# A change to a kernel

A Trainium2 kernel in raw Bass. Each change is traced through the code before it is run; then its result is given, and at the end why.

## The inputs

The reference program's inputs, by name, type and shape:

~~~text
x: float32 [1250, 1024]
src: int32 [20000]
dst: int32 [20000]
L0_gnn_W: float32 [4, 1024, 256]
L0_gnn_a_l: float32 [4, 256]
L0_gnn_a_r: float32 [4, 256]
L0_ffn_rail_maker: float32 [4, 64, 16, 16]
L0_ffn_rail_up_proj: float32 [4, 64, 64, 16]
L0_ffn_w_cproj: float32 [1024, 16384]
L1_gnn_W: float32 [1024, 1024]
L1_gnn_b: float32 [1024]
L1_ffn_w1s: float32 [1024, 256]
L1_ffn_w2s: float32 [1024, 256]
L1_ffn_w3s: float32 [256, 1024]
L1_ffn_W1: float32 [8, 1024, 256]
L1_ffn_W2: float32 [8, 1024, 256]
L1_ffn_W3: float32 [8, 256, 1024]
L1_ffn_Wg: float32 [1024, 8]
~~~

## The kernel

This version passes the check below. Parts that the changes do not touch are left out, as marked.

~~~python
from contextlib import ExitStack
import concourse.bass as bass
from concourse import mybir
F32 = mybir.dt.float32
F32R = mybir.dt.float32r
F16 = mybir.dt.float16
I32 = mybir.dt.int32
U16 = mybir.dt.uint16
ALU = mybir.AluOpType
ACT = mybir.ActivationFunctionType
AX = mybir.AxisListType
NODES = 1250
# ... lines 13 to 15 left out
P = 125
TILES = NODES // P
# ... lines 18 to 22 left out
BANK = 512
# ... lines 24 to 26 left out
PAIRS = RAILS // 2
EXPERTS = 8
INTER = 256
SLOT = 128
SLOTS = (NODES - EXPERTS) // SLOT + EXPERTS
# ... lines 32 to 69 left out
def opening(nc, ident, room, counts, ct, cnt, deg, indeg, X_all, x, w, a_l, a_r, z_d, el, er, src, dst, maker, up, combs, scales, spare, eps):
# ... lines 71 to 73 left out
    with ExitStack() as ctx:
# ... lines 75 to 87 left out
        begin, before = c.sb("begin", [TILES, 1], F32), c.sb("before", [TILES, TILES], F32)
# ... lines 89 to 116 left out
        ps_t = c.ps("ps_t", [128, 3, BANK])
# ... lines 118 to 130 left out
        x_turned, xt_set, z_sum, z_set = c.sem("x_turned"), c.sem("xt_set"), c.sem("z_sum"), c.sem("z_set")
# ... lines 132 to 139 left out
        with nc.Block() as block:
            @block.sync
            def _(sp):
# ... lines 143 to 147 left out
                sp.dma_start(up_c, up.rearrange("(o r) j h k -> (r j) o (h k)", r=8)).then_inc(weights_in, 16)
# ... lines 149 to 168 left out
            def _(pool):
                nc.gpsimd.memset(ident[:], 0.0).then_inc(ident_zero, 1)
                pool.wait_ge(ident_zero, 1)
                nc.gpsimd.affine_select(out=ident[:], in_=ident[:], compare_op=ALU.not_equal, fill=1.0, base=0,
# ... lines 173 to 196 left out
            def _(dve):
# ... lines 198 to 275 left out
                def comb_scales():
# ... lines 277 to 284 left out
                    nc.vector.tensor_scalar(scales["gelu"][:], two[:].bitcast(F32), 2.0 ** -COMB_UP / XN_UP, None, ALU.mult)
# ... lines 286 to 343 left out
            def _(pe):
                def turn(t):
                    pe.wait_ge(xn_set, t + 1)
                    if t >= 1:
                        pe.wait_ge(tu_ready, t)
                    for k in range(KT):
                        mm = nc.tensor.transpose(ps_t[:, k // 4, (k % 4) * 128:(k % 4) * 128 + P], xn[:, k * 128:(k + 1) * 128],
                                                 ident[0:P, 0:P])
                    mm.then_inc(x_turned, 1)
                def combine():
                    pe.wait_ge(spread_set, 2)
                    for o in range(OCTETS):
                        if o >= 3:
                            pe.wait_ge(comb_set, o - 2)
                        for h in range(HEADS):
                            mm = nc.tensor.matmul(ps_t[:, o % 3, h * 128:(h + 1) * 128],
# ... lines 360 to 374 left out
                nc.tensor.transpose(ps_z[0:2 * GROUPS, 0, 0:P], ends[:], ident[0:P, 0:P]).then_inc(ends_turned, 1)
                pe.wait_ge(ends_set, 1)
                nc.tensor.transpose(ps_z[0:TILES, 1, 0:2 * GROUPS], ends_col[:, 0:1].broadcast_to((2 * GROUPS, TILES)),
                                    ident[0:2 * GROUPS, 0:2 * GROUPS]).then_inc(ends_out, 1)
# ... lines 379 to 382 left out
                for t in range(TILES):
# ... lines 384 to 398 left out
                    if t == 0:
                        combine()
                        pe.wait_ge(comb_set, OCTETS)
                        turn(0)
                    pe.wait_ge(xt_set, t + 1)
                    half_z(t, 0)
                    pe.wait_ge(f_ready, t + 1)
                    for j in range(TILES):
                        mm = nc.tensor.transpose(ps_t[0:P, j // 4, (j % 4) * P:(j % 4 + 1) * P],
                                                 count_f[:, j * P:(j + 1) * P], ident[0:P, 0:P])
                    mm.then_inc(turned, 1)
                    half_z(t, 1)
                    if t + 1 < TILES:
                        turn(t + 1)
            @block.scalar
            def _(act):
# ... lines 415 to 417 left out
                def x_copy(t):
# ... lines 419 to 421 left out
                    for h in range(2):
                        cp = nc.scalar.copy(xt[t % 2][:, 4 * h:4 * h + 4, :],
                                            ps_t[:, h, :].rearrange("p (k f) -> p k f", f=128)[:, :, 0:P])
                    cp.then_inc(xt_set, 1)
                def z_copy(t, half):
# ... lines 427 to 430 left out
                    nc.scalar.copy(z[:, half * BANK:(half + 1) * BANK], ps_z[:, half, :]).then_inc(z_set, 1)
# ... lines 432 to 443 left out
                for t in range(TILES):
# ... lines 445 to 449 left out
                    if t == 0:
                        for o in range(OCTETS):
                            act.wait_ge(comb_sum, o + 1)
                            nc.scalar.copy(comb[:, o, :], ps_t[:, o % 3, :]).then_inc(comb_set, 1)
# ... lines 454 to 462 left out
                    for a, b in ((0, 4), (4, 8), (8, TILES)):
                        cp = nc.scalar.copy(ct[:, a:b, t * P:(t + 1) * P], ps_t[0:P, a // 4, 0:(b - a) * P]
# ... lines 465 to 473 left out
def attention(nc, X, ident, ct, cnt, z_d, el, er, deg, dis, stat_parts, spare, mean_var, std, rstd, eps):
# ... lines 475 to 480 left out
    with ExitStack() as ctx:
# ... lines 482 to 493 left out
        with ExitStack() as inner:
# ... lines 495 to 498 left out
            with nc.Block() as block:
# ... lines 500 to 532 left out
                def _(act):
                    def take_rows(n, row, h):
                        act.wait_ge(rows_turned, n + 1)
                        for a, w in ((0, 4), (4, 4), (8, TILES - 8)):
                            cp = nc.scalar.copy(row[:, h, a * P:(a + w) * P], ps_row[n % 2][0:P, a // 4, 0:w * P])
# ... lines 538 to 554 left out
                def _(pe):
                    def spread(n, col, h):
                        if n >= 2:
                            pe.wait_ge(rows_set, n - 1)
                        for t in range(TILES):
                            mm = nc.tensor.transpose(ps_row[n % 2][:, t // 4, (t % 4) * P:(t % 4 + 1) * P],
                                                     col[:, t, h:h + 1].broadcast_to((P, 128)), ident[0:P, 0:P])
# ... lines 562 to 577 left out
        def bank(g, d):
            return (g * HALF_T + d) % BANKS
        with nc.Block() as block:
            @block.vector
            def _(dve):
# ... lines 583 to 596 left out
                def take(g):
                    h, half = g // 2, g % 2
                    dve.wait_ge(used, (g + 1) * TILES)
                    a = bank(g, 0)
# ... lines 601 to 611 left out
                    for d in range(HALF_T):
                        b = bank(g, d)
# ... lines 614 to 667 left out
            def _(pe):
                pe.wait_ge(ones_set, 1)
                for m, (h, half, s) in enumerate(body):
# ... lines 671 to 674 left out
                    for d in range(HALF_T):
# ... lines 676 to 678 left out
                        mm = nc.tensor.matmul(ps_o[:, bank(g, d), 0:ZW], wt[m % DEEP][:, d * P:(d + 1) * P],
                                              zh[:, h, s, :], start=(s == 0), stop=(s == TILES - 1))
                    mm.then_inc(used, 1)
def rails(nc, X, mean_var, rstd, ident, combs, scales, cproj, stat_parts, w_land, row, next_scales, w_next, bias, std, eps, rooms, xt_d):
# ... lines 683 to 687 left out
    UNITS = PAIRS // 2
# ... lines 689 to 696 left out
    PARTS = ((0, 0, 2), (2, 4, 5), (0, 2, 4))
    TOP = {"b12": 0, "b11": 1, "b22": 2, "b21": 3}
    END = UNITS - 1
# ... lines 700 to 703 left out
    A_TURN = (0, 1, 0, 1, 2, 3, 2, 3)
    W_TURN = (0, 1, 2, 3, 2, 3, 4, 5)
    with ExitStack() as ctx:
# ... lines 707 to 770 left out
        with nc.Block() as block:
            @block.sync
            def _(sp):
# ... lines 774 to 817 left out
                def body(u, left):
# ... lines 819 to 832 left out
                    if left == 1:
                        sp.wait_ge(xs_in[0], 128 * UNITS - 64)
                        sp.wait_ge(xs_in[1], 128 * UNITS)
# ... lines 836 to 873 left out
            def _(act):
                def x_hi(t):
# ... lines 876 to 878 left out
                    nc.scalar.copy(by_four(stage[t % STAGES]["hi"]), turned(t)).then_inc(xt_hi_set, 1)
# ... lines 880 to 888 left out
                def gelu(name, j, before, room, junk_of):
                    bank, lo, hi = PARTS[j]
                    act.wait_ge(h_sum, before + j + 1)
                    if j == 0 and room is not None:
                        act.wait_ge(a_lo_set, room)
                    if j == 0 and junk_of is not None:
                        act.wait_ge(summed, junk_of)
                    if hi - lo == 2:
                        source = ps[:, 5 + bank:7 + bank, 0:2 * W].rearrange("p a (h f) -> p a h f", h=2)
                        to = raw[name][:, :, lo * P:hi * P].rearrange("p (a h) f -> p a h f", a=2)
                    else:
                        source = ps[:, 5 + bank, 0:HEADS * P].rearrange("p (h f) -> p h f", h=HEADS)
                        to = raw[name][:, :, lo * P:hi * P]
                    nc.scalar.activation(to, source, ACT.Gelu, scale=scales["gelu"][:, 0:1]).then_inc(gelu_set[name], 1)
# ... lines 903 to 926 left out
                def end_a_hi(p):
                    n, turn = 7 * END + p, 7 * END + A_TURN[p]
# ... lines 929 to 959 left out
                gelu("a11", 0, 0, None, None)
                gelu("a11", 1, 0, None, None)
                x_hi(TILES - 1)
                a_hi(0, 0, 0, 0)
                gelu("a11", 2, 0, None, None)
                a_hi(0, 0, 0, 1)
                w_hi(0, 1, 0)
                for j in range(3):
                    gelu("a21", j, 3, None, None)
                def body(u, b, left):
                    for q in range(7):
                        if q < 6:
                            a_hi(u, q + 1, b, 0)
                            a_hi(u, q + 1, b, 1)
                            if isinstance(u, int) and u == 0 and q == 0:
                                for j in range(3):
                                    gelu("a22", j, 6, None, None)
# ... lines 977 to 987 left out
                        if q == 1:
                            for j in range(3):
                                gelu("a12", j, 12 * u + 9, 14 * u + 2, 4 * u + 4)
                        if q == 2:
                            w_sum("b12", u + 1, "a21", 14 * u + 8)
                        if q == 4:
                            for j in range(3):
                                gelu("a21", j, 12 * u + 12, 14 * u + 8, 4 * u + 5)
                            w_sum("b11", u + 1, "a22", 14 * u + 12)
                        if q == 5:
                            for j in range(3):
                                gelu("a11", j, 12 * u + 15, 14 * u + 14, None)
                            w_sum("b22", u + 1, "a22", 14 * u + 12)
                        if q == 6:
                            for j in range(3):
                                gelu("a22", j, 12 * u + 18, 14 * u + 12, 4 * u + 7)
# ... lines 1004 to 1008 left out
                for j in range(3):
                    gelu("a12", j, 12 * END + 9, 14 * END + 2, 4 * END + 4)
# ... lines 1011 to 1019 left out
            def _(dve):
# ... lines 1021 to 1061 left out
                def end_a_lo(p):
                    part, turn = hid[(p + 1) % 2], 7 * END + A_TURN[p]
                    for piece in range(2):
                        dve.wait_ge(a_hi_set, 2 * turn + piece + 1)
# ... lines 1066 to 1293 left out
            def _(pe):
                pe.sem_inc(acc_sum, 10)
                def turn(t):
                    pe.wait_ge(xn_set, t + 1)
                    if t == 4:
                        pe.wait_ge(xt_lo_set, 1)
                    if t >= HALF_T:
                        pe.wait_ge(xt_lo_set, max(HALF_T, t - 1))
                    for k in range(KT):
                        mm = nc.tensor.transpose(ps[:, turn_bank(t) + k // 4, (k % 4) * P:(k % 4 + 1) * P],
                                                 xn[t % 2][:, k * 128:(k + 1) * 128], ident[0:P, 0:P])
                    mm.then_inc(xt_turned, 1)
                def hidden(name, j, before, turns):
                    pair, half = BLOCK[name]
                    bank, lo, hi = PARTS[j]
# ... lines 1309 to 1313 left out
                    for h in range(HEADS):
                        at = 5 + bank + (h // 2 if hi - lo == 2 else 0)
# ... lines 1316 to 1347 left out
                for t in range(TILES - 1):
                    turn(t)
# ... lines 1350 to 1352 left out
                turn(TILES - 1)
# ... lines 1354 to 1396 left out
def graph_layer(nc, X, mean_var, rstd, ident, w_part, row, scales, counts, dis, indeg, combs, stat_parts, std, eps, own_w1g, own_w2, Wg, w1s, w2s):
# ... lines 1398 to 1400 left out
    with ExitStack() as ctx:
# ... lines 1402 to 1440 left out
        with nc.Block() as block:
            @block.sync
            def _(sp):
# ... lines 1444 to 1448 left out
                sp.dma_start(own_w1g[:, :, INTER:INTER + EXPERTS], Wg.rearrange("(k p) f -> p k f", p=128)).then_inc(shared_in, 16)
                sp.dma_start(own_w1g[:, :, 0:INTER], w1s.rearrange("(k p) f -> p k f", p=128)).then_inc(shared_in, 16)
# ... lines 1451 to 1470 left out
            def _(act):
                def x_hi(t):
# ... lines 1473 to 1475 left out
                    for a in range(2):
                        cp_ = nc.scalar.copy(xt[t % 2]["hi"][:, 4 * a:4 * a + 4, :], ps_x[a][:, :, 0:P])
                    cp_.then_inc(xt_hi_set, 1)
                def count_hi(j):
# ... lines 1480 to 1482 left out
                    nc.scalar.copy(cp[j % RING][:], cnt[j % RING][:]).then_inc(c_hi_set, 1)
                def big_high():
                    act.wait_ge(big_set, 1)
                    nc.scalar.copy(big_hi[:], big[:]).then_inc(big_hi_set, 1)
                def pick_copy(half):
                    act.wait_ge(picked, half + 1)
                    nc.scalar.copy(h_pick[:, half, :], ps_x[half][0:PICKS].rearrange("p a f -> p (a f)")).then_inc(h_pick_set, 1)
# ... lines 1490 to 1515 left out
            def _(dve):
# ... lines 1517 to 1574 left out
                nc.vector.tensor_copy(own[:], ident[0:P, 0:P]).then_inc(own_set, 1)
# ... lines 1576 to 1631 left out
            def _(pe):
                def turn(t):
                    pe.wait_ge(xn_set, t + 1)
                    if t >= 1:
                        pe.wait_ge(xt_lo_set, t)
                    for k in range(KT):
                        mm = nc.tensor.transpose(ps_x[k // 4][:, k % 4, 0:P], xn[t % 2][:, k * 128:(k + 1) * 128],
                                                 ident[0:P, 0:P])
                    mm.then_inc(turned, 1)
                turn(0)
                for t in range(TILES):
                    pe.wait_ge(xt_lo_set, t + 1)
                    if t + 1 < TILES:
                        turn(t + 1)
# ... lines 1646 to 1687 left out
                    nc.tensor.matmul(ps_z[(TILES + j) % 3][:, half * BANK:(half + 1) * BANK], big_lo[:, j * P:(j + 1) * P],
                                     h_pick[:, half, :], start=False, stop=True).then_inc(summed, 1)
                for j in range(TILES):
                    pe.wait_ge(c_hi_set, j + 1)
                    aggregate(j, 0)
                    if j == 0:
                        pick_out(0)
                        aggregate(0, 1)
                        pick_out(1)
                        pe.wait_ge(big_lo_set, 1)
                        add_low(0, 0)
                        continue
                    if j == 1:
                        add_low(0, 1)
                    add_low(j, 0)
                    aggregate(j, 1)
                    add_low(j, 1)
def experts(nc, X, mean_var, rstd, ident, own_w1g, own_w2, w3s, W1, W2, W3, xn_d, out):
    TE = [P, TILES, EXPERTS]
    RING = 3
    XN = 3
    with ExitStack() as ctx:
        c = Core(nc, ctx, "ffn")
        logits = c.sb("logits", TE, F32)
        tokens, slot_expert = c.sb("tokens", [SLOT, SLOTS], I32), c.sb("slot_expert", [1, SLOTS], I32)
        xn = [c.sb(f"xn{k}", [P, DIM], F32) for k in range(XN)]
        xt = [c.sb(f"xt{k}", [128, KT, SLOT], F32) for k in range(2)]
        own_w3 = c.sb("own_w3", [128, 2, DIM], F32)
        w12 = [c.sb(f"w12_{k}", [128, KT, 2 * INTER], F32) for k in range(RING)]
        w3 = [c.sb(f"w3_{k}", [128, 2, DIM], F32) for k in range(RING)]
        gelu_f = [c.sb(f"gelu{k}", [SLOT, INTER], F32) for k in range(2)]
        gate_f = [c.sb(f"gate{k}", [SLOT, INTER], F32) for k in range(2)]
        own_gt = c.sb("own_gt", [128, TILES, 2, P], F32)
        gt = [c.sb(f"gt{k}", [128, 2, SLOT], F32) for k in range(2)]
        xg = [c.sb(f"xg{k}", [SLOT, DIM], F32) for k in range(2)]
        res = [c.sb(f"res{k}", [SLOT, DIM], F32) for k in range(2)]
        best, best_key = c.sb("best", [P, TILES], F32), c.sb("best_key", [P, TILES], F32)
        rank_i, rank = c.sb("rank_i", TE, I32), c.sb("rank", TE, F32)
        is_best, key, hot = c.sb("is_best", TE, F32), c.sb("key", TE, F32), c.sb("hot", TE, F32)
        upper, ones = c.sb("upper", [P, P], F32), c.sb("ones", [P, P], F32)
        cum = c.sb("cum", [P, TILES + 1, EXPERTS], F32)
        level_i, level = c.sb("level_i", [P, EXPERTS, TILES], I32), c.sb("level", [P, EXPERTS, TILES], F32)
        above = c.sb("above", [P, EXPERTS, TILES], F32)
        slots, upto, base = [c.sb(n, [P, EXPERTS], F32) for n in ("slots", "upto", "base")]
        order_i, order = c.sb("order_i", [P, EXPERTS, EXPERTS], I32), c.sb("order", [P, EXPERTS, EXPERTS], F32)
        counted = c.sb("counted", [P, EXPERTS, EXPERTS], F32)
        place1, place2, place3 = c.sb("place1", TE, F32), c.sb("place2", TE, F32), c.sb("place3", TE, F32)
        pos, pos_i = c.sb("pos", [P, TILES], F32), c.sb("pos_i", [P, TILES], I32)
        slot_i, slot = c.sb("slot_i", [1, SLOTS, EXPERTS], I32), c.sb("slot", [1, SLOTS, EXPERTS], F32)
        past = c.sb("past", [1, SLOTS, EXPERTS], F32)
        of_slot = c.sb("of_slot", [1, SLOTS], F32)
        node_i, node1 = c.sb("node_i", [P, TILES], I32), c.sb("node1", [P, TILES], F32)
        lane_i, lane = c.sb("lane_i", [P, SLOT], I32), c.sb("lane", [P, SLOT], F32)
        first_i, first = c.sb("first_i", [P, SLOTS], I32), c.sb("first", [P, SLOTS], F32)
        low_i, high_i = c.sb("low_i", [P, TILES], I32), c.sb("high_i", [P, TILES], I32)
        low, high = c.sb("low", [P, TILES], F32), c.sb("high", [P, TILES], F32)
        in_lane, in_slot = c.sb("in_lane", [P, TILES, SLOT], F32), c.sb("in_slot", [P, TILES, SLOTS], F32)
        put = c.sb("put", [P, TILES, SLOTS], F32)
        nobody, token_f = c.sb("nobody", [SLOT, SLOTS], F32), c.sb("token_f", [SLOT, SLOTS], F32)
# ... lines 1747 to 1752 stand in the diff
        xn_set, xn_stored = c.sem("xn_set"), [c.sem(f"xn_stored{k}") for k in range(XN)]
        turned, xt_set, up_sum = c.sem("turned"), c.sem("xt_set"), c.sem("up_sum")
        gelu_set, logits_set, gate_set = c.sem("gelu_set"), c.sem("logits_set"), c.sem("gate_set")
        g_turned, gt_set, y_sum, y_taken = c.sem("g_turned"), c.sem("gt_set"), c.sem("y_sum"), c.sem("y_taken")
        xs_stored = [c.sem(f"xs_stored{k}") for k in range(TILES)]
        blank, xg_in = c.sem("blank"), [c.sem(f"xg_in{k}") for k in range(2)]
        out_stored = [c.sem(f"out_stored{k}") for k in range(2)]
        made, upper_set, step, hot_set, ranked = [c.sem(n) for n in ("made", "upper_set", "step", "hot_set", "ranked")]
        put_set, slot_set = c.sem("put_set"), c.sem("slot_set")
        placed, tokens_set = c.sem("placed"), c.sem("tokens_set")
        UNITS = TILES + SLOTS
        with nc.Block() as block:
            @block.sync
            def _(sp):
                sp.dma_start(own_w3[:], w3s.rearrange("(k p) f -> p k f", p=128)).then_inc(own_in, 16)
                for t in range(TILES):
                    sp.wait_ge(xn_set, t + 1)
                    rows_to(sp, xn_d[t * P:(t + 1) * P, :], xn[t % XN][:], xn_stored[t % XN])
                sp.wait_ge(slot_set, 1)
                sources = [w.rearrange("e (k p) f -> e p k f", p=128) for w in (W1, W2, W3)]
                def load(s):
                    r = s % RING
                    which = sp.value_load(slot_expert[0:1, s:s + 1], min_val=0, max_val=EXPERTS - 1)
                    if s >= RING:
                        sp.wait_ge(up_sum, TILES + s - RING + 1)
                    sp.dma_start(w12[r][:, :, 0:INTER], sources[0][which]).then_inc(up_in[r], 16)
                    sp.dma_start(w12[r][:, :, INTER:2 * INTER], sources[1][which]).then_inc(up_in[r], 16)
                    if s >= RING:
                        sp.wait_ge(y_sum, 2 * (TILES + s - RING) + 2)
                    sp.dma_start(w3[r][:], sources[2][which]).then_inc(down_in[r], 16)
                for s in range(SLOTS):
                    load(s)
            @block.gpsimd
            def _(pool):
                nc.gpsimd.iota(rank_i[:], [[0, TILES], [-1, EXPERTS]], base=EXPERTS, channel_multiplier=0).then_inc(made, 1)
                nc.gpsimd.iota(level_i[:], [[0, EXPERTS], [SLOT, TILES]], base=0, channel_multiplier=0).then_inc(made, 1)
                nc.gpsimd.iota(order_i[:], [[-1, EXPERTS], [1, EXPERTS]], base=0, channel_multiplier=0).then_inc(made, 1)
                nc.gpsimd.iota(slot_i[:], [[1, SLOTS], [0, EXPERTS]], base=0, channel_multiplier=0).then_inc(made, 1)
                nc.gpsimd.iota(node_i[:], [[P, TILES]], base=1, channel_multiplier=1).then_inc(made, 1)
                nc.gpsimd.iota(lane_i[:], [[1, SLOT]], base=0, channel_multiplier=0).then_inc(made, 1)
                nc.gpsimd.iota(first_i[:], [[SLOT, SLOTS]], base=0, channel_multiplier=0).then_inc(made, 1)
                nc.gpsimd.memset(ones[:], 1.0).then_inc(made, 1)
                pool.wait_ge(made, 8)
                nc.gpsimd.affine_select(out=upper[:], in_=ones[:], compare_op=ALU.is_gt, fill=0.0, base=0,
                                        pattern=[[1, P]], channel_multiplier=-1).then_inc(upper_set, 1)
                for b in range(2):
                    nc.gpsimd.memset(xg[b][:], 0.0).then_inc(blank, 1)
                pool.wait_ge(blank, 2)
                for k in range(XN):
                    pool.wait_ge(xn_stored[k], 32 * ((TILES - 1 - k) // XN + 1))
                pool.wait_ge(tokens_set, 1)
                def gather(s):
                    if s >= 2:
                        pool.wait_ge(turned, 2 * (TILES + s - 2) + 2)
                    nc.gpsimd.indirect_dma_start(out=xg[s % 2][:], out_offset=None, in_=xn_d,
                                                 in_offset=bass.IndirectOffsetOnAxis(ap=tokens[:, s:s + 1], axis=0),
                                                 bounds_check=NODES - 1, oob_is_err=False).then_inc(xg_in[s % 2], 16)
                def scatter(s):
                    pool.wait_ge(y_taken, 2 * (TILES + s) + 2)
                    nc.gpsimd.indirect_dma_start(out=out, out_offset=bass.IndirectOffsetOnAxis(ap=tokens[:, s:s + 1], axis=0),
                                                 in_=res[s % 2][:], in_offset=None, bounds_check=NODES - 1,
                                                 oob_is_err=False, compute_op=ALU.add).then_inc(out_stored[s % 2], 16)
                gather(0)
                gather(1)
                for t in range(TILES):
                    pool.wait_ge(xs_stored[t], 32)
                gather(2)
                for s in range(SLOTS):
                    if s + 3 < SLOTS:
                        gather(s + 3)
                    scatter(s)
                for b in range(2):
                    pool.wait_ge(out_stored[b], 16 * ((SLOTS - 1 - b) // 2 + 1))
            @block.scalar
            def _(act):
                def x_copy(u):
                    n = P if u < TILES else SLOT
                    for h in range(2):
                        act.wait_ge(turned, 2 * u + h + 1)
                        if u >= 2:
                            act.wait_ge(up_sum, u - 1)
                        nc.scalar.copy(xt[u % 2][:, 4 * h:4 * h + 4, 0:n], ps_t[h][:, :, 0:n]).then_inc(xt_set, 1)
                def gelu(u):
                    n = P if u < TILES else SLOT
                    act.wait_ge(up_sum, u + 1)
                    if u >= 2:
                        act.wait_ge(gate_set, u - 1)
                    nc.scalar.activation(gelu_f[u % 2][0:n, :], ps_a[u % 2][0:n, 0:INTER], ACT.Gelu).then_inc(gelu_set, 1)
# ... lines 1841 to 1859 stand in the diff
                for t in range(TILES):
                    store(t)
                x_copy(TILES)
                gelu(TILES)
                x_copy(TILES + 1)
                for u in range(TILES, UNITS):
                    g_copy(u)
                    if u + 1 < UNITS:
                        gelu(u + 1)
                    if u + 2 < UNITS:
                        x_copy(u + 2)
            @block.vector
            def _(dve):
                n = [0]
                def chain(ins):
                    n[0] += 1
                    ins.then_inc(step, 1)
                    dve.wait_ge(step, n[0])
                def bc(a, shape, axis):
                    return a.unsqueeze(axis).broadcast_to(shape)
                def normalise(t):
                    if t >= XN:
                        dve.wait_ge(turned, 2 * (t - XN) + 2)
                        dve.wait_ge(xn_stored[t % XN], 32 * (t // XN))
                    nc.vector.tensor_scalar(xn[t % XN][:], X[:, t, :], mean_var[:, t, 0:1], rstd[:, t:t + 1],
                                            ALU.subtract, ALU.mult).then_inc(xn_set, 1)
                def gate(u):
                    m = P if u < TILES else SLOT
                    dve.wait_ge(gelu_set, u + 1)
                    if u < TILES:
                        nc.vector.tensor_copy(logits[:, u, :], ps_a[u % 2][0:P, INTER:INTER + EXPERTS]).then_inc(logits_set, 1)
                    if u >= 2:
                        dve.wait_ge(g_turned, u - 1)
                    nc.vector.tensor_tensor(gate_f[u % 2][0:m, :], gelu_f[u % 2][0:m, :], ps_b[u % 2][0:m, 0:INTER],
                                            ALU.mult).then_inc(gate_set, 1)
                def own_out(t):
                    for h in range(2):
                        cols = slice(h * BANK, (h + 1) * BANK)
                        dve.wait_ge(y_sum, 2 * t + h + 1)
                        nc.vector.tensor_tensor(X[:, t, cols], ps_y[0:P, h, :], X[:, t, cols], ALU.add).then_inc(y_taken, 1)
                def slot_out(s):
                    u = TILES + s
                    if s >= 2:
                        dve.wait_ge(out_stored[s % 2], 16 * ((s - 2) // 2 + 1))
                    for h in range(2):
                        cols = slice(h * BANK, (h + 1) * BANK)
                        dve.wait_ge(y_sum, 2 * u + h + 1)
                        nc.vector.tensor_copy(res[s % 2][:, cols], ps_y[:, h, :]).then_inc(y_taken, 1)
                normalise(0)
                normalise(1)
                normalise(2)
                dve.wait_ge(made, 8)
                for a, b in ((rank, rank_i), (level, level_i), (order, order_i), (node1, node_i), (lane, lane_i), (first, first_i)):
                    nc.vector.tensor_copy(a[:], b[:])
                nc.vector.tensor_copy(slot[:], slot_i[:])
                chain(nc.vector.memset(cum[:, 0, :], 0.0))
                for u in range(TILES):
                    gate(u)
                    if u + 3 < TILES:
                        normalise(u + 3)
                dve.wait_ge(logits_set, TILES)
                chain(nc.vector.tensor_reduce(best[:], logits[:], AX.X, ALU.max))
                chain(nc.vector.tensor_tensor(is_best[:], logits[:], bc(best[:], TE, 2), ALU.is_equal))
                chain(nc.vector.tensor_tensor(key[:], is_best[:], rank[:], ALU.mult))
                chain(nc.vector.tensor_reduce(best_key[:], key[:], AX.X, ALU.max))
                nc.vector.tensor_tensor(hot[:], key[:], bc(best_key[:], TE, 2), ALU.is_equal).then_inc(hot_set, 1)
                own_out(0)
                dve.wait_ge(ranked, 1)
                all_of = ps_b[0][0:P, 0:TILES * EXPERTS].rearrange("p (t e) -> p t e", e=EXPERTS)
                rank_of = ps_a[0][0:P, 0:TILES * EXPERTS].rearrange("p (t e) -> p t e", e=EXPERTS)
                for t in range(TILES):
                    chain(nc.vector.tensor_tensor(cum[:, t + 1, :], cum[:, t, :], all_of[:, t, :], ALU.add))
                chain(nc.vector.tensor_tensor(above[:], level[:], bc(cum[:, TILES, :], [P, EXPERTS, TILES], 2), ALU.is_lt))
                chain(nc.vector.tensor_reduce(slots[:], above[:], AX.X, ALU.add))
                chain(nc.vector.scalar_tensor_tensor(counted[:], order[:], 0.0, bc(slots[:], [P, EXPERTS, EXPERTS], 1),
                                                     ALU.is_le, ALU.mult))
                chain(nc.vector.tensor_reduce(upto[:], counted[:], AX.X, ALU.add))
                chain(nc.vector.tensor_tensor(past[:], slot[:], bc(upto[0:1, :], [1, SLOTS, EXPERTS], 1), ALU.is_ge))
                chain(nc.vector.tensor_reduce(of_slot[:], past[:], AX.X, ALU.add))
                nc.vector.tensor_scalar(slot_expert[:], of_slot[:], float(EXPERTS - 1), None, ALU.min).then_inc(slot_set, 1)
                own_out(1)
                chain(nc.vector.tensor_tensor(base[:], upto[:], slots[:], ALU.subtract))
                chain(nc.vector.tensor_tensor(place1[:], cum[:, 0:TILES, :], rank_of, ALU.add))
                chain(nc.vector.scalar_tensor_tensor(place2[:], bc(base[:], TE, 1), float(SLOT), place1[:], ALU.mult, ALU.add))
                chain(nc.vector.tensor_tensor(place3[:], place2[:], hot[:], ALU.mult))
                chain(nc.vector.tensor_reduce(pos[:], place3[:], AX.X, ALU.add))
                chain(nc.vector.tensor_copy(pos_i[:], pos[:]))
                nc.vector.tensor_scalar(low_i[:], pos_i[:], SLOT - 1, None, ALU.bitwise_and)
                chain(nc.vector.tensor_scalar(high_i[:], pos_i[:], 4096 - SLOT, None, ALU.bitwise_and))
                nc.vector.tensor_copy(high[:], high_i[:])
                chain(nc.vector.tensor_copy(low[:], low_i[:]))
                chain(nc.vector.tensor_tensor(in_slot[:], bc(first[:], [P, TILES, SLOTS], 1), bc(high[:], [P, TILES, SLOTS], 2),
                                              ALU.is_equal))
                nc.vector.tensor_tensor(put[:], in_slot[:], bc(node1[:], [P, TILES, SLOTS], 2), ALU.mult)
                nc.vector.tensor_tensor(in_lane[:], bc(lane[:], [P, TILES, SLOT], 1), bc(low[:], [P, TILES, SLOT], 2),
                                        ALU.is_equal).then_inc(put_set, 1)
                own_out(2)
                dve.wait_ge(placed, 1)
                chain(nc.vector.tensor_scalar(nobody[:], ps_a[1][:, 0:SLOTS], 0.0, float(2 * NODES), ALU.is_equal, ALU.mult))
                chain(nc.vector.scalar_tensor_tensor(token_f[:], ps_a[1][:, 0:SLOTS], -1.0, nobody[:], ALU.add, ALU.add))
                nc.vector.tensor_copy(tokens[:], token_f[:]).then_inc(tokens_set, 1)
                for t in range(3, TILES):
                    own_out(t)
                gate(TILES)
                for s in range(SLOTS):
                    if s + 1 < SLOTS:
                        gate(TILES + s + 1)
# ... lines 1967 to 1973 stand in the diff
                    else:
# ... lines 1975 to 1982 stand in the diff
                        for k in range(4):
                            mm = nc.tensor.transpose(ps_t[h][:, k, 0:m], x[0:m, (4 * h + k) * 128:(4 * h + k + 1) * 128],
                                                     ident[0:m, 0:m])
                        mm.then_inc(turned, 1)
                def up(u):
# ... lines 1988 to 1993 stand in the diff
                    else:
                        m, s = SLOT, u - TILES
                        pe.wait_ge(up_in[s % RING], 32 * (s // RING + 1))
                        wa, wb = w12[s % RING][:, :, 0:INTER], w12[s % RING][:, :, INTER:2 * INTER]
                    na = INTER + EXPERTS if u < TILES else INTER
                    for k in range(KT):
                        pe.wait_ge(xt_set, 2 * u + k // 4 + 1)
                        nc.tensor.matmul(ps_a[b][0:m, 0:na], xt[b][:, k, 0:m], wa[:, k, :], start=(k == 0), stop=(k == KT - 1))
# ... lines 2002 to 2015 stand in the diff
                    pe.wait_ge(gt_set, u + 1)
                    if u < TILES:
                        g, w = own_gt[:, u], own_w3
                        if u == 0:
                            pe.wait_ge(own_in, 16)
                    else:
                        s = u - TILES
                        g, w = gt[u % 2], w3[s % RING]
                        pe.wait_ge(down_in[s % RING], 16 * (s // RING + 1))
                    for h in range(2):
                        if u >= 1:
                            pe.wait_ge(y_taken, 2 * (u - 1) + h + 1)
                        for k in range(2):
# ... lines 2029 to 2045 stand in the diff
                down(1)
                down(2)
                pe.wait_ge(put_set, 1)
                for t in range(TILES):
                    mm = nc.tensor.matmul(ps_a[1][:, 0:SLOTS], in_lane[:, t, :], put[:, t, :], start=(t == 0), stop=(t == TILES - 1))
# ... lines 2051 to 2065 stand in the diff
    def scratch(name, shape, dt=F32):
        return nc.dram_tensor(name, shape, dt, kind="Internal").ap()
    counts = scratch("counts", (NODES, NODES), U16)
    z_d = scratch("z_d", (NODES, DIM))
    xn_d = scratch("xn_d", (NODES, DIM))
    xt_d = scratch("xt_d", (2, 128, TILES, RAILS // 8 * P), F16)
    with ExitStack() as ctx:
        keep = Core(nc, ctx, "keep")
        X_all = keep.sb("X", [128, TILES, DIM], F32)
        X = X_all[0:P]
        ident = keep.sb("ident", [128, 128], F32)
        mean_var, rstd = keep.sb("mean_var", [P, TILES, 2], F32), keep.sb("rstd", [P, TILES], F32)
        el, er = keep.sb("el", [P, TILES, HEADS], F32), keep.sb("er", [P, TILES, HEADS], F32)
        dis = keep.sb("dis", [P, TILES], F32)
        stat_parts = keep.sb("stat_parts", [P, TILES, 2, 6], F32)
        scales = {n: keep.sb(f"scale_{n}", [128, 1], F32) for n in ("gelu", "hidden", "out")}
        deg, indeg = keep.sb("deg", [P, TILES], F32), keep.sb("indeg", [P, TILES], F32)
        std, eps = keep.sb("std", [P, TILES], F32), keep.sb("eps", [P, 1], F32)
        spare = [keep.sb("own_w1g", [128, KT * (INTER + EXPERTS)], F32), keep.sb("own_w2", [128, KT * INTER], F32)]
        own_w1g, own_w2 = [room[:].rearrange("p (k f) -> p k f", k=KT) for room in spare]
        early = ctx.enter_context(ExitStack())
        c = Core(nc, early, "early")
        combs = {n: c.sb(f"comb_{n}", [128, RAILS // 8, HEADS, 128], F16) for n in ("hi", "lo")}
        with ExitStack() as counting:
            c = Core(nc, counting, "counts")
            room = c.sb("room", [128, 2 * TILES * NODES], U16)
            ct, cnt = [room[0:P, k * TILES * NODES:(k + 1) * TILES * NODES].rearrange("p (t d) -> p t d", t=TILES) for k in range(2)]
            opening(nc, ident, room, counts, ct, cnt, deg, indeg, X_all, x, W0, a_l, a_r, z_d, el, er, src, dst, maker, up, combs, scales, spare, eps)
            attention(nc, X, ident, ct, cnt, z_d, el, er, deg, dis, stat_parts, spare, mean_var, std, rstd, eps)
        recycle(nc)
        c = Core(nc, early, "carried")
        w_land = [c.sb(f"w_land{k}", [128, HEADS, DIM], F32) for k in range(2)]
        w_part = {n: w_land[k][:].rearrange("p k d -> p (k d)").bitcast(F16).rearrange("p (k d) -> p k d", k=KT)
                  for k, n in enumerate(("hi", "lo"))}
        row = c.sb("row", [128, DIM], F32)
        next_scales = {n: c.sb(n, [128, 1], I32 if n.endswith("up") else F32) for n in ("w_up", "w_down", "h_up", "h_down")}
        rails(nc, X, mean_var, rstd, ident, combs, scales, cproj, stat_parts, w_land, row, next_scales, W1g, b1g, std, eps, spare, xt_d)
        graph_layer(nc, X, mean_var, rstd, ident, w_part, row, next_scales, counts, dis, indeg, combs, stat_parts, std, eps, own_w1g, own_w2, Wg, w1s, w2s)
        early.close()
        recycle(nc)
        experts(nc, X, mean_var, rstd, ident, own_w1g, own_w2, w3s, W1, W2, W3, xn_d, out)
def kernel(x, src, dst, L0_gnn_W, L0_gnn_a_l, L0_gnn_a_r, L0_ffn_rail_maker, L0_ffn_rail_up_proj, L0_ffn_w_cproj,
           L1_gnn_W, L1_gnn_b, L1_ffn_w1s, L1_ffn_w2s, L1_ffn_w3s, L1_ffn_W1, L1_ffn_W2, L1_ffn_W3, L1_ffn_Wg):
    import numpy as np
    import concourse.bacc as bacc
    from concourse.bass_utils import run_bass_kernel_spmd
    laid = {
        "x": np.asarray(x),
        "src": np.asarray(src).reshape(CHUNKS, P).T,
        "dst": np.asarray(dst).reshape(CHUNKS, P).T,
        "W0": np.asarray(L0_gnn_W).transpose(1, 0, 2).reshape(DIM, DIM),
        "a_l": np.asarray(L0_gnn_a_l).reshape(DIM),
        "a_r": np.asarray(L0_gnn_a_r).reshape(DIM),
        "maker": np.asarray(L0_ffn_rail_maker).transpose(1, 3, 0, 2),
        "up": np.asarray(L0_ffn_rail_up_proj).transpose(1, 3, 0, 2),
        "cproj": np.asarray(L0_ffn_w_cproj).T,
        "W1g": np.asarray(L1_gnn_W).T,
        "b1g": np.asarray(L1_gnn_b),
        "w1s": np.asarray(L1_ffn_w1s), "w2s": np.asarray(L1_ffn_w2s), "w3s": np.asarray(L1_ffn_w3s),
# ... lines 2125 to 2135 left out
~~~

## The check

Each version is built for the chip and then run in the instruction-level simulator with its race detector on. The run must end, and the outputs must be finite and agree with the reference within bounds. A version can fail by a data race, a semaphore race, a deadlock, NaN or inf, wrong values, a read of memory that it has not written, or a refusal by the build. The simulator fills memory that was never written with NaN and refuses most reads of bytes that still belong to an earlier tile.

## Change 1, to the kernel above

~~~diff
--- before.py
+++ after.py
@@ -1747,6 +1747,7 @@
         ps_t = [c.ps(f"ps_t{k}", [128, 4, 128]) for k in range(2)]
         ps_a = [c.ps(f"ps_a{k}", [SLOT, BANK]) for k in range(2)]
         ps_b = [c.ps(f"ps_b{k}", [SLOT, BANK]) for k in range(2)]
+        ps_g = [bank[:, INTER:2 * INTER].rearrange("p (k f) -> p k f", f=128) for bank in ps_b]
         ps_y = c.ps("ps_y", [SLOT, 2, BANK])
         own_in = c.sem("own_in")
         up_in, down_in = [c.sem(f"up_in{k}") for k in range(RING)], [c.sem(f"down_in{k}") for k in range(RING)]
@@ -1841,19 +1842,19 @@
                 def g_copy(u):
                     act.wait_ge(g_turned, u + 1)
                     if u < TILES:
-                        nc.scalar.copy(own_gt[:, u], ps_t[0][:, 0:2, 0:P]).then_inc(gt_set, 1)
+                        nc.scalar.copy(own_gt[:, u], ps_g[u % 2][:, :, 0:P]).then_inc(gt_set, 1)
                     else:
                         if u >= TILES + 2:
                             act.wait_ge(y_sum, 2 * (u - 2) + 2)
-                        nc.scalar.copy(gt[u % 2][:], ps_t[0][:, 0:2, :]).then_inc(gt_set, 1)
+                        nc.scalar.copy(gt[u % 2][:], ps_g[u % 2]).then_inc(gt_set, 1)
                 def store(t):
                     act.wait_ge(y_taken, 2 * t + 2)
                     rows_to(act, out[t * P:(t + 1) * P, :], X[:, t, :], xs_stored[t])
                 x_copy(0)
                 for u in range(TILES):
+                    gelu(u)
                     if u + 1 < TILES:
                         x_copy(u + 1)
-                    gelu(u)
                     if u >= 1:
                         g_copy(u - 1)
                 g_copy(TILES - 1)
@@ -1967,7 +1968,7 @@
                     slot_out(s)
             @block.tensor
             def _(pe):
-                def turn(u, g_done):
+                def turn(u):
                     if u < TILES:
                         pe.wait_ge(xn_set, u + 1)
                         x, m = xn[u % XN], P
@@ -1975,8 +1976,6 @@
                         s = u - TILES
                         pe.wait_ge(xg_in[s % 2], 16 * (s // 2 + 1))
                         x, m = xg[s % 2], SLOT
-                    if g_done:
-                        pe.wait_ge(gt_set, g_done)
                     for h in range(2):
                         if u >= 1:
                             pe.wait_ge(xt_set, 2 * (u - 1) + h + 1)
@@ -1988,6 +1987,7 @@
                     b = u % 2
                     if u >= 2:
                         pe.wait_ge(gate_set, u - 1)
+                        pe.wait_ge(gt_set, u - 1)
                     if u < TILES:
                         m = P
                         wa, wb = own_w1g, own_w2
@@ -2002,14 +2002,14 @@
                         mm = nc.tensor.matmul(ps_b[b][0:m, 0:INTER], xt[b][:, k, 0:m], wb[:, k, :], start=(k == 0),
                                               stop=(k == KT - 1))
                     mm.then_inc(up_sum, 1)
-                def gate_turn(u, x_done):
+                def gate_turn(u):
                     m = P if u < TILES else SLOT
                     pe.wait_ge(gate_set, u + 1)
-                    pe.wait_ge(xt_set, x_done)
-                    if u >= 1:
-                        pe.wait_ge(gt_set, u)
+                    if u >= 2:
+                        pe.wait_ge(gt_set, u - 1)
                     for k in range(2):
-                        mm = nc.tensor.transpose(ps_t[0][:, k, 0:m], gate_f[u % 2][0:m, k * 128:(k + 1) * 128], ident[0:m, 0:m])
+                        mm = nc.tensor.transpose(ps_g[u % 2][:, k, 0:m], gate_f[u % 2][0:m, k * 128:(k + 1) * 128],
+                                                 ident[0:m, 0:m])
                     mm.then_inc(g_turned, 1)
                 def down(u):
                     m = P if u < TILES else SLOT
@@ -2029,17 +2029,18 @@
                             mm = nc.tensor.matmul(ps_y[0:m, h, :], g[:, k, :], w[:, k, h * BANK:(h + 1) * BANK], start=(k == 0),
                                                   stop=(k == 1))
                         mm.then_inc(y_sum, 1)
-                turn(0, 0)
+                turn(0)
                 for u in range(TILES):
+                    up(u)
                     if u + 1 < TILES:
-                        turn(u + 1, max(u - 1, 0))
-                    up(u)
+                        turn(u + 1)
                     if u >= 1:
-                        gate_turn(u - 1, 2 * min(u + 2, TILES))
+                        gate_turn(u - 1)
                 down(0)
-                gate_turn(TILES - 1, 2 * TILES)
+                gate_turn(TILES - 1)
                 pe.wait_ge(hot_set, 1)
                 pe.wait_ge(upper_set, 1)
+                pe.wait_ge(gt_set, TILES - 1)
                 flat = hot[:].rearrange("p t e -> p (t e)")
                 nc.tensor.matmul(ps_a[0][0:P, 0:TILES * EXPERTS], upper[:], flat, start=True, stop=True)
                 nc.tensor.matmul(ps_b[0][0:P, 0:TILES * EXPERTS], ones[:], flat, start=True, stop=True).then_inc(ranked, 1)
@@ -2051,15 +2052,15 @@
                 mm.then_inc(placed, 1)
                 for t in range(3, TILES):
                     down(t)
-                turn(TILES, TILES)
+                turn(TILES)
                 up(TILES)
-                turn(TILES + 1, TILES)
+                turn(TILES + 1)
                 for u in range(TILES, UNITS):
-                    gate_turn(u, 2 * min(u + 2, UNITS))
+                    gate_turn(u)
                     if u + 1 < UNITS:
                         up(u + 1)
                     if u + 2 < UNITS:
-                        turn(u + 2, u + 1)
+                        turn(u + 2)
                     down(u)
 def program(nc, out, x, src, dst, W0, a_l, a_r, maker, up, cproj, W1g, b1g, w1s, w2s, w3s, W1, W2, W3, Wg):
     Core.spent.clear()
~~~

### Trace

1. The hunks in diff order.
 - 1747: `ps_g`, a view of columns 256:512 of each `ps_b` bank as [128, 2, 128].
 - 1841: `g_copy` reads `ps_g[u % 2]` instead of `ps_t[0]`; ACT runs `gelu(u)` before `x_copy(u + 1)`.
 - 1967/1975: `turn` loses `g_done` and its `gt_set` wait.
 - 1987: `up` gains `gt_set >= u - 1` for u >= 2.
 - 2002: `gate_turn` loses the `xt_set` wait, its `gt_set` wait weakens from u to u - 1, and its target moves to `ps_g[u % 2]`.
 - 2029: the PE loop becomes up, turn, gate_turn; `gt_set >= TILES - 1` is added before the ranking matmuls.
 - 2051: the calls in the slot phase change arguments only.

2. Shapes and operands. `ps_b` is [128, 512] fp32, one 2 KiB bank. Columns 256:512 split into k = 2, f = 128. `gate_turn` with m = 125 writes `[:, k, 0:125]` from `gate_f[0:125, 128 columns]`, so 128 x 125 with `ident[0:125, 0:125]`. The copy to `own_gt[:, u]`, [128, 2, 125], reads exactly those columns. For slots m = 128 and all of [128, 2, 128] is written before `gt[u % 2][:]` takes it. ScalarE may read PSUM and TensorE may write it. No space is added, since `ps_g` is a view. `up` writes only 0:256 of `ps_b` (`0:INTER`), so the two uses hold disjoint columns.

3. Do the written-bits suffer from sharing? The Trainium skill's PSUM page says `first_mm` clears the bits of the whole bank but not its data. The danger is a transpose landing between two matmuls of `up`'s k loop in the same bank. PE issues in program order, and each `up` is eight uninterrupted pairs, `start` at k = 0 and `stop` at k = 7. `gate_turn(u)` follows the whole of `up(u)` and, through `gate_set >= u + 1`, DVE's read of its result. The second transpose clears the bits of the first but leaves its values. No accumulation is broken.

4. Who may touch bank `ps_b[u % 2]` at the same time? That page also makes any two engines in one bank and quadrant a collision, even at disjoint columns, so each pair needs a wait.
 - DVE `gate(u)` reads 0:256, then increments `gate_set` to u + 1; `gate_turn(u)` waits for that. Closed.
 - ACT `g_copy(u)` reads after `g_turned >= u + 1`. The next PE write to the bank is `up(u + 2)`, which waits `gt_set >= u + 1`, the increment of `g_copy(u)`. For u = 0, `up(2)` waits for 1; for u = 7, `up(9)` waits for 8.
 - DVE `gate(u + 2)` reads the bank only after `gelu_set >= u + 3`, which follows `up_sum`, which follows that `gt_set` wait. So ACT and DVE never meet there.
 - PE in the other bank: `gate_turn(u - 1)` stands after `up(u)`, whose bank has the other parity.

5. The ranking matmuls. `ones` writes `ps_b[0]`, last used by unit 8. `g_copy(8)` raises `gt_set` to 9, and the new wait asks for TILES - 1 = 9. `g_copy(9)` may still run, but in `ps_b[1]`. `ps_a[0]` was read by gelu(8) and gate(8), both before `hot_set`. DVE reads `all_of` and `rank_of` before `put_set`; `up(10)`, the next writer of both banks, stands behind PE's `put_set` wait. `ps_a[1]`, read for the tokens, is rewritten by `up(11)`, after `turn(10)` waited for `xg_in[0]`, whose gather waited for `tokens_set`. All covered.

6. The waits removed with `g_done` and `x_done`. They guarded `ps_t[0]` between x and gate transposes. After the change only `turn` writes `ps_t`. `turn(u)` half 0 waits `xt_set >= 2(u-1)+1`, the read of `ps_t[0]` by `x_copy(u - 1)`; half 1 waits for 2(u-1)+2. At u = 1 these are 1 and 2, at u = 26, 51 and 52. Did the removed waits protect SBUF too? `xt[u % 2]` is guarded by `up_sum >= u - 1` in `x_copy`; `gate_f[u % 2]` by DVE's `g_turned >= u - 1`; `gelu_f` by `gate_set >= u - 1`; `gt` by `y_sum >= 2(u-2)+2`; `xn` and `xg` by `turned`. Each wait remains.

7. Does the new own-phase order lock?
 - Trip 0: PE up(0) needs xt_set 2 from x_copy(0), which precedes the ACT loop, and turn(0) precedes it. gelu(0) needs up_sum 1. turn(1) needs xt_set 1 and 2; x_copy(1) then has turned 3 and 4.
 - Trip 1: up(1) needs xt_set 4. turn(2), then gate_turn(0) needs gate_set 1, from gate(0) after gelu(0). ACT: gelu(1), x_copy(2), g_copy(0).
 - Trip 2: up(2) needs gate_set 1, gt_set 1, xt_set 6. ACT's trip 1 supplies the last two without needing up(2).
 - Trip 5: up(5) needs gt_set 4 = g_copy(3), in ACT trip 4, which needs g_turned 4 = gate_turn(3), in PE trip 4. gate(3) needs gelu(3) and g_turned 2. `normalise(5)` follows gate(2), so turn(5) in trip 4 has its rows.
 - Trip 9: gate_turn(8) issues, g_copy(8) follows gelu(9). down(0) needs gt_set 1; gate_turn(9) needs gate_set 10 and gt_set 8; then gt_set 9 is reachable, as g_copy(8) waits only for g_turned 9.
 No cycle.

8. Slot phase, UNITS = 10 + 17 = 27. turn(10), up(10) (gate_set 9, gt_set 9), turn(11). ACT does x_copy(10), gelu(10), x_copy(11), needing up_sum 10 for the last. u = 10: gate_turn needs gate_set 11 and gt_set 9; up(11) needs gt_set 10, left by g_copy(9) before the stores; turn(12) needs xt_set 23 and 24; down(10) needs gt_set 11. u = 11: up(12) needs gate_set 11 and gt_set 11, g_copy(10). u = 18: up(19) needs gt_set 18 = g_copy(17), whose y_sum 32 comes from down(15). u = 26: gate_turn and down only. turn(u + 2) still precedes down(u) and the gather order is unaltered: gather(4) follows scatter(0), which needs y_taken 22 from down(10), while turn(14) is in trip 12. The chain advances.

9. Semaphores. `gt_set` rises only on ACT, `g_turned` and `up_sum` only on PE, `gate_set` only on DVE, each by 1 in queue order. PE's added waits name thresholds of a single producer, and nothing clears them.

10. Weighing. The riskiest new access is PE's `up(u + 2)` and the `ones` matmul writing the bank that ACT's `g_copy` reads. `pe.wait_ge(gt_set, u - 1)` closes the first and `pe.wait_ge(gt_set, TILES - 1)` the second. No order was found open and no cycle appeared, so the forecast is a pass.

Verdict before the run: it passes the check (chance of passing: 93 in 100).

### Result

The version passed the check. It also gave the right result on a Trainium2 chip.

## Why change 1 passed

A near version failed with a data race:

~~~text
PsumBankConflict: PSUM bank conflict (core 0): PE WRITE(ffn_ps_b0) and the earlier Activation READ(ffn_ps_b0) both use PSUM bank 4, partitions 0-31, and nothing orders them: the earlier instruction is Activation instruction #982 and engine PE is only synchronized with Activation instructions through #980.
Prior Instruction I-13378 : ACT TensorCopy wait:S[ffn_g_turned]>=1 out=[dt.float32@ffn_own_gt_set:[[2500, 128], [1, 250]]] in=[dt.float32@ffn_ps_b0_set+256:[[512, 128], [128, 2], [1, 125]]]  update:S[ffn_gt_set]++1
[cut]
~~~

From that version to this one:

~~~diff
--- before.py
+++ after.py
@@ -1988,4 +1988,5 @@
                     if u >= 2:
                         pe.wait_ge(gate_set, u - 1)
+                        pe.wait_ge(gt_set, u - 1)
                     if u < TILES:
                         m = P
@@ -2040,4 +2041,5 @@
                 pe.wait_ge(hot_set, 1)
                 pe.wait_ge(upper_set, 1)
+                pe.wait_ge(gt_set, TILES - 1)
                 flat = hot[:].rearrange("p t e -> p (t e)")
                 nc.tensor.matmul(ps_a[0][0:P, 0:TILES * EXPERTS], upper[:], flat, start=True, stop=True)
~~~

The change puts the gate transposes into columns 256:512 of the same `ps_b` bank whose columns 0:256 `up` fills. The place most easily broken is the next PE write to that bank while ACT's `g_copy` still reads it. `up(u)` writes `ps_b[u % 2]`, whose columns 256:512 were last read by `g_copy(u - 2)`, which raises `gt_set` to u - 1; `pe.wait_ge(gt_set, u - 1)` in `up` waits for exactly that. For the ranking matmul with `ones`, which writes `ps_b[0]`, `pe.wait_ge(gt_set, TILES - 1)` waits for 9, the increment of `g_copy(8)`.

The near version lacks both lines. Its message names an ACT read of `ffn_ps_b0` at offset 256 that waits `ffn_g_turned` >= 1, which is `g_copy(0)`, against a PE write to the same bank. The PE write is likely a `ps_b[0]` matmul of `up(2)`, since the message does not print that instruction. `gate_set >= 1` covers DVE's read in `gate(0)`, not ACT's copy. The ranking matmul's race without its own wait is not run separately.

The deciding rule, that two engines may not share a bank and quadrant at once even at disjoint columns, comes from the Trainium skill's PSUM page; the message applies it by bank and partitions.

The trace in hindsight. The forecast was right. Step 4 decided it, with step 5 for the ranking matmuls: both name the `gt_set` waits that the near version lacks, and its message confirms the hazard.



The result settles the doubts on order in step 7, on the slot phase in step 8 and on the cleared written-bits in step 3.

To carry over. When a second use moves into spare columns of a PSUM bank, check that every later writer of that bank, one-off matmuls included, comes after a wait on its own engine that covers the new reader; a wait for the bank's old reader on another engine than the new one does not cover it, unless that old reader itself came after a wait that covers the new one.
